# A change to a kernel

A Trainium2 kernel in raw Bass. Each change is traced through the code before it is run; then its result is given, and at the end why.

## The inputs

The reference program's inputs, by name, type and shape:

~~~text
dense_ctx: float32 [2048, 16]
ids: int32 [2048, 16]
tbl_0: float32 [1000, 256]
tbl_1: float32 [1250, 256]
tbl_2: float32 [1000, 256]
tbl_3: float32 [12500, 256]
tbl_4: float32 [1000, 256]
tbl_5: float32 [1250, 256]
tbl_6: float32 [1250, 256]
tbl_7: float32 [12500, 256]
tbl_8: float32 [1000, 256]
tbl_9: float32 [12500, 256]
tbl_10: float32 [12500, 256]
tbl_11: float32 [12500, 256]
tbl_12: float32 [1250, 256]
tbl_13: float32 [1250, 256]
tbl_14: float32 [12500, 256]
tbl_15: float32 [1250, 256]
W_top1: float32 [64, 512]
b_top1: float32 [512]
W_top2: float32 [512, 256]
b_top2: float32 [256]
W_top3: float32 [256, 1]
L0_rec_Ws: float32 [3, 16, 256]
L0_rec_bs: float32 [3, 16]
~~~

## The kernel

This version passes the check below. Parts that the changes do not touch are left out, as marked.

~~~python
from contextlib import ExitStack
import numpy as np
import concourse.bass as bass
from concourse import mybir
F32 = mybir.dt.float32
I32 = mybir.dt.int32
U32 = mybir.dt.uint32
ALU = mybir.AluOpType
ACT = mybir.ActivationFunctionType
P = 128
NF = 16
E = 256
HALVES = 2
NL = 3
NQ = 4
QF = NF // NQ
GROUPS = 4
GR = P // GROUPS
BANK = 512
BLOCK = QF * QF * P
UNITS = ((1, 0), (2, 0), (2, 1), (3, 0), (3, 1), (3, 2))
NU = len(UNITS)
PARTS = ("u0", "u1", "u2", "sq", "u3", "u4", "u5", "i0", "i1")
PAIRS = (("u0", "u1"), ("u2", "sq"), ("u3", "u4"), ("u5",), ("i0", "i1"))
LAST_PARTS = ("u0", "u1", "u2", "sq", "u3", "i0", "u4", "i1", "u5")
LAST_PAIRS = (("u0", "u1"), ("u2", "sq"), ("u3", "u4"), ("i0", "i1"), ("u5",))
NPARTS, NPAIRS = len(PARTS), len(PAIRS)
TILES = NQ * HALVES
TBANK = {(0, 0): 2, (0, 1): 2, (1, 0): 2, (1, 1): 0, (2, 0): 1, (2, 1): 2, (3, 0): 0, (3, 1): 1}
TFORMER = {(0, 0): (2, 1), (0, 1): (0, 0), (1, 0): (0, 1), (1, 1): (3, 0),
           (2, 0): (3, 1), (2, 1): (1, 0), (3, 0): (1, 1), (3, 1): (2, 0)}
FIRST_TBANK = TBANK | {(0, 0): 0, (0, 1): 1}
FIRST_TFORMER = {(1, 1): (0, 0), (2, 0): (0, 1), (2, 1): (1, 0), (3, 0): (1, 1), (3, 1): (2, 0)}
FIRST_READ = (1, 0)
WARM = {"first": 28, "second": 22, "last": 14, "tail": 10, "end": 8}
PROD_RING = 3
INTRA = 6
VECTOR_INNER = (1,)
PIECES = 2
OP = NF // PIECES
SLICES = {1: 5, 2: 6}
TURN = ("feat", "mlp_a", "mlp_b", "yt", "mlp_c")
MLP_SLOTS = ("mlp_a", "mlp_b", "mlp_c")
MLP_GROUP = 4
MLP_STEPS = 7
TAIL_GROUPS = (3, 1)
LAST_OP = 4
TAIL_MOVERS = (("scalar",) * 6 + ("vector",),
               ("scalar", "vector", "scalar", "vector", "scalar", "vector", "scalar"))
VECTOR_SUMS = {(2, 1): 4, (2, 2): 8, (1, 1): 7, (1, 2): 6}
def build(nc, tables, ids, w0t, w12t, bias0, bias12, dense, w1, b1, w2, b2, w3,
          identity, sel0, fold, y_out):
    NB = ids.shape[1] // NF
    H1, H2 = w1.shape[1], w2.shape[2]
    M1, M2 = H1 // P, H2 // P
    KH = w1.shape[0]
    ND = dense.shape[0]
    NT = NB // MLP_GROUP - 1
    LAST = NB - 1
    MC = MLP_GROUP * P
    with ExitStack() as ctx:
        def sb(name, shape, dt=F32):
            return ctx.enter_context(nc.sbuf_tensor(name, shape, dt))
        def ps(name, shape):
            return ctx.enter_context(nc.psum_tensor(name, shape, F32))
        def sem(name):
            return ctx.enter_context(nc.semaphore(name))
        x_rows = sb("x_rows", [P, 2, NF, E])
        xt = sb("xt", [P, 2, HALVES, NF, P])
        sq = sb("sq", [P, HALVES, NF * P])
        prod = sb("prod", [P, PROD_RING, HALVES, BLOCK])
# ... lines 72 to 74 left out
        yt_sb = sb("yt_sb", [P, QF, P])
        z_all = sb("z_all", [P, 2, NL, NF])
        y_last = sb("y_last", [P, QF, GROUPS, 2, LAST_OP])
        outer = sb("outer", [P, PIECES, OP, NF * NF])
        feat = sb("feat", [KH, NB * P])
# ... lines 80 to 96 left out
        t_ps = ps("t_ps", [P, 3, QF, P])
        z_ps = ps("z_ps", [P, 2, BANK])
        y_ps = ps("y_ps", [P, QF, GROUPS, 2, NF])
        turn_ps = ps("turn_ps", [P, BANK])
        zs_ps = ps("zs_ps", [P, BANK])
# ... lines 102 to 108 left out
        copied = sem("copied")
        squared = sem("squared")
        multiplied = sem("multiplied")
# ... lines 112 to 124 left out
        y_copied = sem("y_copied")
# ... lines 126 to 131 left out
        turn_moved = sem("turn_moved")
        tail_ready = sem("tail_ready")
        tail_moved = sem("tail_moved")
        stored = sem("stored")
        SETUP_LOADS = 6
        MLP_LOADS = 6
        GATHER = 16 * QF
        block = ctx.enter_context(nc.Block())
        def tile(b, q, half):
            return TILES * b + HALVES * q + half
        def pairs_of(b):
            return LAST_PAIRS if b == LAST else PAIRS
        def part(b, name):
            return NPARTS * b + (LAST_PARTS if b == LAST else PARTS).index(name)
        def tbank(b, q, half):
            return (FIRST_TBANK if b == 0 else TBANK)[q, half]
        def copies(b, q, half):
            return tile(b, q, 1 - half if (b, q) == (0, FIRST_READ[0]) else half) + 1
        def weights_of(names):
            return 1 if "sq" in names else 3 - len(names) if len(names) == 1 else 0
        def pair_no(b, k):
            return NPAIRS * b + k
        def product(b, u, half):
            return HALVES * (NU * b + u) + half
        def last_unit():
            return x_rows[:, (LAST - 1) % 2, :, :].rearrange("p (h f) e -> p h (f e)", h=HALVES)
        def unit_part(m):
            return part(m // NU, f"u{m % NU}")
        def vector_sums(b, layer):
            return VECTOR_SUMS.get((NB - b, layer), 0)
        def z_count(b, layer):
            n = 2 * NF * b + NF * layer
            return n - vector_count(b, layer)
        def vector_count(b, layer):
            return sum(n for (back, at), n in VECTOR_SUMS.items() if (NB - back, at) <= (b, layer))
        def slices(b, layer):
            return SLICES[layer] if (b, layer) < (LAST - 1, 2) else 0
        def slice_count(b, layer):
            return sum(slices(back, at) for back in range(b + 1) for at in (1, 2) if (back, at) <= (b, layer))
        def op(b):
            return LAST_OP if b == LAST else OP
        def vector_channels(b):
            return NF - LAST_OP if b == LAST else NF
        def piece(b, layer, o):
            return 2 * PIECES * b + vector_channels(b) // op(b) * (layer - 1) + o // op(b)
        def mlp_slot(frame, kind):
            t, at = divmod(frame - MLP_GROUP - 1, MLP_GROUP)
            s = MLP_SLOTS.index(kind)
            if t < 0 or frame > LAST:
                return None
# ... lines 182 to 186 left out
            if frame == LAST:
                return t, M1 + s, range(M1)
            return t, M1 + at - 2, range(M1 // 2 * s, M1 // 2 * (s + 1))
        def ends_step(frame, kind):
            at = mlp_slot(frame, kind)
            return at is not None and at[2].stop in (1, M2 if at[1] == M1 + M2 else M1)
        def has_turn(frame, kind):
            if kind == "feat":
                return 0 <= frame - 2 < NB
            if kind in MLP_SLOTS:
                return ends_step(frame, kind)
            return frame < NB
        def turn(frame, kind):
            before = sum(has_turn(f, k) for f in range(frame) for k in TURN)
            return before + sum(has_turn(frame, k) for k in TURN[:TURN.index(kind)])
        def mlp_turn(t, i):
            for frame in range(NB):
                for kind in MLP_SLOTS:
                    if ends_step(frame, kind) and mlp_slot(frame, kind)[:2] == (t, i):
                        return turn(frame, kind)
        def tail_moves(g, i, engine):
            return sum(TAIL_MOVERS[at // MLP_STEPS][at % MLP_STEPS] == engine for at in range(MLP_STEPS * g + i))
        def wait_tail_moved(waiter, g, i):
            engine = TAIL_MOVERS[g][i]
            moved = {"scalar": tail_moved, "vector": vector_moved}[engine]
            waiter.wait_ge(moved, tail_moves(g, i + 1, engine))
        def tail_bank(g, i):
            lo, hi = tail_columns(g)
            n = hi - lo
            if i == M1 + M2:
                at = 0 if g == 0 else MC - n
                return t_ps[0:1, 2, :, :].rearrange("p f s -> p (f s)")[:, at:at + n]
            if g == 0 and i < 3:
                return t_ps[:, i, :, :].rearrange("p f s -> p (f s)")[:, 0:n]
            if g == 0:
                return (z_ps[:, 0, 0:n], z_ps[:, 1, 0:n], zs_ps[:, 0:n])[i - 3]
            if i < 2:
                return t_ps[:, i, :, :].rearrange("p f s -> p (f s)")[:, 0:n]
            return (z_ps[:, 0, 0:n], z_ps[:, 1, 0:n], zs_ps[:, 0:n], turn_ps[:, 0:n])[i - 2]
        def tail_columns(g):
            first = sum(TAIL_GROUPS[:g]) * P
            return first, first + TAIL_GROUPS[g] * P
        @block.sync
        def _(sp):
# ... lines 231 to 240 left out
            sp.wait_ge(gathered[0][NQ - 1], GATHER)
            sp.dma_start(feat[KH - ND:KH, :], dense).then_inc(mlp_loaded, 16)
            sp.dma_start(w1_sb[:, :], w1).then_inc(mlp_loaded, 16)
            sp.dma_start(b1_sb[:, :], b1).then_inc(mlp_loaded, 16)
# ... lines 245 to 247 left out
            for t in range(NT):
                sp.wait_ge(turn_moved, mlp_turn(t, MLP_STEPS - 1) + 1)
                sp.dma_start(y_out[:, t * MC:(t + 1) * MC], y_row[:, :]).then_inc(stored, 16)
            for g in range(len(TAIL_GROUPS)):
# ... lines 252 to 256 left out
        def _(pool):
            def gather(b, first, last):
                if not b < NB:
                    return
                par = b % 2
                for f in range(first, last):
                    if b >= 2 and (f == first or f % QF == 0):
                        pool.wait_ge(transposed, tile(b - 2, f // QF, 1) + 1)
                    pool.indirect_dma_start(
                        out=x_rows[:, par, f, :], out_offset=None, in_=tables[f],
                        in_offset=bass.IndirectOffsetOnAxis(ap=ids_sb[:, NF * b + f:NF * b + f + 1].bitcast(U32), axis=0),
                    ).then_inc(gathered[par][f // QF], 16)
            def inner_pairs(b, pair, apart):
                pool.wait_ge(copied, tile(b, 2 * pair + 1, 1) + 1)
                pool.wait_ge(contracted, part(b - 1, f"i{pair}") + 1)
                x = xt[:, b % 2, :, 2 * pair * QF:(2 * pair + 2) * QF, :].rearrange("p h (q i) s -> p h q (i s)", i=QF)
                q = 1 if pair == 0 and b in VECTOR_INNER else 0
                for d in apart:
                    at = sum(QF - nearer for nearer in range(1, d)) * P
                    n = (QF - d) * P
                    pool.tensor_tensor(intra[:, pair, :, q:, at:at + n], x[:, :, q:, 0:n],
                                       x[:, :, q:, d * P:d * P + n], ALU.mult).then_inc(intra_done, 1)
            def multiply_last_unit(half):
                q, r = UNITS[NU - 1]
                pool.wait_ge(copied, tile(LAST, q, half) + 1)
                pool.wait_ge(transposed, tile(LAST - 1, NQ - 1, 1) + 1)
                pool.tensor_tensor(
                    last_unit()[:, half, :].rearrange("p (f g s) -> p f g s", f=QF, g=QF),
                    xt[:, LAST % 2, half, q * QF:(q + 1) * QF, :].unsqueeze(2).to_broadcast([P, QF, QF, P]),
                    xt[:, LAST % 2, half, r * QF:(r + 1) * QF, :].unsqueeze(1).to_broadcast([P, QF, QF, P]),
                    ALU.mult).then_inc(pool_multiplied, 1)
            def outer_last(layer):
                if layer == 1:
                    pool.wait_ge(y_copied, 1)
                    pool.wait_ge(z0_moved, NB)
                pool.wait_ge(z_ready, z_count(LAST, layer - 1))
                pool.wait_ge(vector_summed, vector_count(LAST, layer - 1))
                o = NF - LAST_OP
                y = y_last[:, :, :, layer - 1, :].rearrange("p f c o -> p o (f c)")
                pool.tensor_tensor(
                    outer[:, o // OP, o % OP:o % OP + LAST_OP, :].rearrange("p o (g f) -> p o g f", g=NF),
                    y.unsqueeze(2).to_broadcast([P, LAST_OP, NF, NF]),
                    z_all[:, LAST % 2, layer - 1, :].unsqueeze(1).unsqueeze(3).to_broadcast([P, LAST_OP, NF, NF]),
                    ALU.mult).then_inc(pool_outer, 1)
            pool.wait_ge(ids_first, 16)
            gather(0, 0, 2 * QF)
            gather(0, 2 * QF, 3 * QF)
            pool.wait_ge(transposed, tile(0, 1, 1) + 1)
            gather(0, 3 * QF, NF)
            pool.wait_ge(transposed, tile(0, 2, 1) + 1)
            pool.wait_ge(ids_loaded, 16)
            gather(1, 0, QF)
            pool.wait_ge(transposed, tile(0, 3, 0) + 1)
            gather(1, QF, 2 * QF)
            pool.wait_ge(transposed, tile(0, 3, 1) + 1)
            gather(1, 2 * QF, 3 * QF)
            pool.wait_ge(contracted, part(0, "u2") + 1)
            gather(1, 3 * QF, NF)
            pool.wait_ge(transposed, tile(1, 0, 1) + 1)
            gather(2, 0, QF)
            for b in range(1, NB):
                inner_pairs(b, 0, (1,))
                gather(b + 1, 4, 7)
                inner_pairs(b, 0, (2,))
                gather(b + 1, 7, 10)
                inner_pairs(b, 0, (3,))
                gather(b + 1, 10, 12)
                inner_pairs(b, 1, (1,))
                gather(b + 1, 12, 15)
                inner_pairs(b, 1, (2,))
                gather(b + 1, 15, NF)
                gather(b + 2, 0, 2)
                inner_pairs(b, 1, (3,))
                gather(b + 2, 2, 4)
            multiply_last_unit(0)
            multiply_last_unit(1)
            outer_last(1)
            outer_last(2)
        @block.vector
        def _(dve):
            def multiply(b, u):
                q, r = UNITS[u]
                par = b % 2
                m = NU * b + u
                for half in range(HALVES):
                    if (b, q, half) == (0, *FIRST_READ):
                        dve.wait_ge(transposed, tile(b, q, half) + 1)
                    else:
                        dve.wait_ge(copied, copies(b, q, half))
                    if half == 0 and m >= PROD_RING:
                        dve.wait_ge(contracted, unit_part(m - PROD_RING) + 1)
                    dve.tensor_tensor(
                        prod[:, m % PROD_RING, half, :].rearrange("p (f g s) -> p f g s", f=QF, g=QF),
                        t_ps[:, tbank(b, q, half), :, :].unsqueeze(2).to_broadcast([P, QF, QF, P]),
                        xt[:, par, half, r * QF:(r + 1) * QF, :].unsqueeze(1).to_broadcast([P, QF, QF, P]),
                        ALU.mult).then_inc(multiplied, 1)
            def inner_pairs_first(q):
                dve.wait_ge(copied, tile(0, q, 1) + 1)
                x = xt[:, 0, :, q * QF:(q + 1) * QF, :].rearrange("p h i s -> p h (i s)")
                at = 0
                for d in (1, 2, 3):
                    n = (QF - d) * P
                    dve.tensor_tensor(intra[:, q // 2, :, q % 2, at:at + n], x[:, :, 0:n], x[:, :, d * P:d * P + n],
                                      ALU.mult).then_inc(intra_first, 1)
                    at += n
            def inner_pairs_shared(b):
                if b not in VECTOR_INNER:
                    return
                dve.wait_ge(copied, tile(b, 0, 1) + 1)
                dve.wait_ge(contracted, part(b - 1, "i0") + 1)
                x = xt[:, b % 2, :, 0:QF, :].rearrange("p h i s -> p h (i s)")
                at = 0
                for d in (1, 2, 3):
                    n = (QF - d) * P
                    dve.tensor_tensor(intra[:, 0, :, 0, at:at + n], x[:, :, 0:n], x[:, :, d * P:d * P + n],
                                      ALU.mult).then_inc(intra_shared, 1)
                    at += n
            def outer_piece(b, layer, o):
# ... lines 375 to 378 left out
                if m < NF:
                    dve.wait_ge(sliced, slice_count(b, layer))
                else:
                    if layer == 1:
                        dve.wait_ge(z0_moved, b + 1)
                        dve.wait_ge(y_turned, b + 1)
                        if b == LAST:
                            dve.wait_ge(y_copied, 1)
                    dve.wait_ge(z_ready, z_count(b, layer - 1))
                    dve.wait_ge(vector_summed, vector_count(b, layer - 1))
                y = y_ps[:, :, :, layer - 1, o:o + n].rearrange("p f c o -> p o (f c)")
                dve.tensor_tensor(
                    outer[:, o // OP, o % OP:o % OP + n, :].rearrange("p o (g f) -> p o g f", g=NF)[:, :, 0:m, :],
                    y.unsqueeze(2).to_broadcast([P, n, m, NF]),
                    z_all[:, b % 2, layer - 1, 0:m].unsqueeze(1).unsqueeze(3).to_broadcast([P, n, m, NF]),
                    ALU.mult).then_inc(outer_done, 1)
            def outer_pieces(b, layer):
                for o in range(0, vector_channels(b), op(b)):
                    outer_piece(b, layer, o)
            def vector_sum(b, layer, first, last):
                dve.wait_ge(zeroed, 1)
                for o in range(first, last):
                    if o < vector_channels(b):
                        dve.wait_ge(outer_done, piece(b, layer, o) + 1)
                    else:
                        dve.wait_ge(pool_outer, layer)
                    dve.scalar_tensor_tensor(
                        outer[:, o // OP, o % OP, :], outer[:, o // OP, o % OP, :],
                        bias12_sb[:, layer - 1, o:o + 1], zeros[:, :], ALU.add, ALU.max,
                        accum_out=z_all[:, b % 2, layer, o:o + 1]).then_inc(vector_summed, 1)
            def tail_vector_move(g, i):
                lo, hi = tail_columns(g)
                src = tail_bank(g, i)
                dve.wait_ge(tail_ready, MLP_STEPS * g + i + 1)
                if i == M1 + M2:
                    dve.wait_ge(stored, 16 * NT)
                    dve.tensor_copy(y_row[:, lo:hi], src).then_inc(vector_moved, 1)
                    return
                out, bias = (h1[:, i, lo:hi], b1_sb[:, i:i + 1]) if i < M1 else (h2[:, i - M1, lo:hi], b2_sb[:, i - M1:i - M1 + 1])
                dve.tensor_scalar(out, src, bias, 0.0, ALU.add, ALU.max).then_inc(vector_moved, 1)
            dve.memset(zeros[:, :], 0.0).then_inc(zeroed, 1)
            for frame in range(LAST):
# ... lines 421 to 432 left out
                multiply(b, 4)
                multiply(b, 5)
                if b == 0:
                    inner_pairs_first(3)
                inner_pairs_shared(b)
                outer_pieces(b - 1, 2)
            multiply(LAST, 0)
            multiply(LAST, 1)
            multiply(LAST, 2)
            multiply(LAST, 3)
            outer_pieces(LAST - 1, 1)
            multiply(LAST, 4)
            vector_sum(LAST - 1, 1, 12, 16)
            outer_pieces(LAST - 1, 2)
            vector_sum(LAST - 1, 2, 8, 16)
            outer_pieces(LAST, 1)
            vector_sum(LAST, 1, 9, 16)
            outer_pieces(LAST, 2)
            vector_sum(LAST, 2, 10, 16)
            tail_vector_move(0, 6)
            tail_vector_move(1, 1)
            tail_vector_move(1, 3)
            tail_vector_move(1, 5)
        @block.scalar
        def _(act):
            def copy_tile(b, q, half):
                if not b < NB:
                    return
                act.wait_ge(transposed, tile(b, q, half) + 1)
                if (b, q, half) == (0, *FIRST_READ):
                    act.wait_ge(multiplied, product(b, 0, half) + 1)
                if (q, half) == (0, 0) and b >= 2:
                    act.wait_ge(multiplied, product(b - 1, 0, 0))
                    act.wait_ge(turn_ready, turn(b - 2, "yt") + 1)
                    if b == 2:
                        act.wait_ge(intra_first, 3 * NQ)
                    else:
                        act.wait_ge(intra_done, INTRA * (b - 2))
                    if b - 2 in VECTOR_INNER:
                        act.wait_ge(intra_shared, 3 * (VECTOR_INNER.index(b - 2) + 1))
                act.activation(xt[:, b % 2, half, q * QF:(q + 1) * QF, :], t_ps[:, tbank(b, q, half), :, :],
                               ACT.Copy).then_inc(copied, 1)
            def square(b, half):
                if half == 0:
                    act.wait_ge(copied, tile(b, 3, 1) + 1)
                    if b > 0:
                        act.wait_ge(contracted, part(b - 1, "sq") + 1)
                act.activation(sq[:, half, :], xt[:, b % 2, half, :, :].rearrange("p f s -> p (f s)"),
                               ACT.Square).then_inc(squared, 1)
            def rectify(b, k):
                if not 0 <= b < NB:
                    return
                m = pair_no(b, k)
                act.wait_ge(contracted, part(b, pairs_of(b)[k][-1]) + 1)
                if m >= 2:
                    act.wait_ge(summed, m - 1)
                n = INTRA * 2 // GROUPS * P if pairs_of(b)[k][0] == "i0" else BANK
                act.activation(relu0[:, m % 2, 0:n], z_ps[:, m % 2, 0:n], ACT.Relu,
                               bias=bias0_sb[:, :]).then_inc(rectified, 1)
            def move_zs(b):
                if not 0 <= b < NB:
                    return
                act.wait_ge(summed, pair_no(b, NPAIRS - 1) + 1)
                act.activation(zs_sb[:, :], zs_ps[:, 0:P], ACT.Copy).then_inc(zs_moved, 1)
            def move_z0(b):
                if not 0 <= b < NB:
                    return
                act.wait_ge(folded, b + 1)
                act.activation(z_all[:, b % 2, 0, :], zs_ps[:, P:P + NF], ACT.Copy).then_inc(z0_moved, 1)
            def move_yt(b):
                if not b < NB:
                    return
                act.wait_ge(turn_ready, turn(b, "yt") + 1)
                act.activation(yt_sb[:, :, :].rearrange("p f s -> p (f s)"), turn_ps[:, :],
                               ACT.Copy).then_inc(turn_moved, 1)
            def slice_outer(b, layer):
                if b < 0 or slices(b, layer) == 0:
                    return
                if layer == 1:
                    act.wait_ge(z0_moved, b + 1)
                    act.wait_ge(y_turned, b + 1)
                if layer == 2 or b > 0:
                    act.wait_ge(z_ready, z_count(b, layer - 1))
                y = y_ps[:, :, :, layer - 1, :].rearrange("p f c o -> p o (f c)")
                out = outer[:, :, :, :].rearrange("p k i (g f) -> p (k i) g f", g=NF)
                for g in range(NF - slices(b, layer), NF):
                    act.activation(out[:, :, g, :], y, ACT.Copy,
                                   scale=z_all[:, b % 2, layer - 1, g:g + 1]).then_inc(sliced, 1)
            def sum_outer(b, layer, first, last):
                if not 0 <= b < NB:
                    return
                for o in range(first, min(last, NF - vector_sums(b, layer))):
                    if o == first or o % op(b) == 0:
                        act.wait_ge(outer_done, piece(b, layer, o) + 1)
                    act.activation(outer[:, o // OP, o % OP, :], outer[:, o // OP, o % OP, :], ACT.Relu,
                                   bias=bias12_sb[:, layer - 1, o:o + 1],
                                   accum_out=z_all[:, b % 2, layer, o:o + 1]).then_inc(z_ready, 1)
            def move_feat(b):
                if not 0 <= b < NB:
                    return
                act.wait_ge(turn_ready, turn(b + 2, "feat") + 1)
                act.activation(feat[0:NL * NF, b * P:(b + 1) * P], turn_ps[0:NL * NF, 0:P],
                               ACT.Copy).then_inc(turn_moved, 1)
            def copy_y_last():
                act.wait_ge(y_turned, NB)
                act.activation(y_last[:, :, :, :, :], y_ps[:, :, :, :, NF - LAST_OP:NF], ACT.Copy).then_inc(y_copied, 1)
            def mlp_move(t, i):
                act.wait_ge(turn_ready, mlp_turn(t, i) + 1)
                if t == 0 and i == 0:
                    act.wait_ge(mlp_loaded, 16 * MLP_LOADS)
                if i < M1:
                    act.activation(h1[:, i, :], turn_ps[:, :], ACT.Relu,
                                   bias=b1_sb[:, i:i + 1]).then_inc(turn_moved, 1)
                elif i < M1 + M2:
                    act.activation(h2[:, i - M1, :], turn_ps[:, :], ACT.Relu,
                                   bias=b2_sb[:, i - M1:i - M1 + 1]).then_inc(turn_moved, 1)
                else:
                    if t > 0:
                        act.wait_ge(stored, 16 * t)
                    act.activation(y_row[:, :], turn_ps[0:1, :], ACT.Copy).then_inc(turn_moved, 1)
            def tail_move(g, i):
                lo, hi = tail_columns(g)
                src = tail_bank(g, i)
                act.wait_ge(tail_ready, MLP_STEPS * g + i + 1)
                if i < M1:
                    act.activation(h1[:, i, lo:hi], src, ACT.Relu,
                                   bias=b1_sb[:, i:i + 1]).then_inc(tail_moved, 1)
                elif i < M1 + M2:
                    act.activation(h2[:, i - M1, lo:hi], src, ACT.Relu,
                                   bias=b2_sb[:, i - M1:i - M1 + 1]).then_inc(tail_moved, 1)
                else:
                    act.activation(y_row[:, lo:hi], src, ACT.Copy).then_inc(tail_moved, 1)
            def mlp_in(frame, kind):
                if ends_step(frame, kind):
                    mlp_move(*mlp_slot(frame, kind)[:2])
# ... lines 568 to 607 left out
            rectify(LAST - 1, 4)
            sum_outer(LAST - 2, 2, 12, 16)
            copy_tile(LAST, 3, 0)
            move_zs(LAST - 1)
            move_feat(LAST - 2)
            rectify(LAST, 0)
            copy_tile(LAST, 3, 1)
            move_z0(LAST - 1)
            square(LAST, 0)
            square(LAST, 1)
            slice_outer(LAST - 1, 1)
            mlp_in(LAST, "mlp_a")
            rectify(LAST, 1)
            sum_outer(LAST - 1, 1, 0, 4)
            sum_outer(LAST - 1, 1, 4, 8)
            sum_outer(LAST - 1, 1, 8, 12)
            mlp_in(LAST, "mlp_b")
            rectify(LAST, 2)
            rectify(LAST, 3)
            sum_outer(LAST - 1, 1, 12, 16)
            sum_outer(LAST - 1, 2, 0, 4)
            rectify(LAST, 4)
            move_yt(LAST)
            move_zs(LAST)
            sum_outer(LAST - 1, 2, 4, 8)
            copy_y_last()
            move_z0(LAST)
            mlp_in(LAST, "mlp_c")
            move_feat(LAST - 1)
            sum_outer(LAST, 1, 0, 2)
            sum_outer(LAST, 1, 2, 4)
            sum_outer(LAST, 1, 4, 6)
            sum_outer(LAST, 1, 6, 8)
            tail_move(0, 0)
            sum_outer(LAST, 1, 8, 10)
            tail_move(0, 1)
            tail_move(0, 2)
            tail_move(0, 3)
            sum_outer(LAST, 2, 0, 2)
            sum_outer(LAST, 2, 2, 4)
            sum_outer(LAST, 2, 4, 6)
            sum_outer(LAST, 2, 6, 8)
            sum_outer(LAST, 2, 8, 10)
            tail_move(0, 4)
            tail_move(0, 5)
            move_feat(LAST)
            tail_move(1, 0)
            tail_move(1, 2)
# ... lines 656 to 658 left out
        def _(pe):
            def transpose_tile(b, q, half):
                if not b < NB:
                    return
                par = b % 2
                if half == 0:
                    pe.wait_ge(gathered[par][q], GATHER * (b // 2 + 1))
                fq, fhalf = FIRST_TFORMER.get((q, half), (NQ, 0)) if b == 0 else TFORMER[q, half]
                fb = b if (fq, fhalf) < (q, half) else b - 1
                if fb >= 0:
                    pe.wait_ge(copied, copies(fb, fq, fhalf))
                    if fq > 0:
                        pe.wait_ge(multiplied, product(fb, UNITS.index((fq, fq - 1)), fhalf) + 1)
                for i in range(QF):
                    mm = pe.transpose(t_ps[:, tbank(b, q, half), i, :],
                                      x_rows[:, par, q * QF + i, half * P:(half + 1) * P], ident[:, :])
                mm.then_inc(transposed, 1)
            def contract(b, name):
                if not 0 <= b < NB:
                    return
                pairs = pairs_of(b)
                k = next(i for i, names in enumerate(pairs) if name in names)
                slot = pairs[k].index(name)
                m = pair_no(b, k)
                if slot == 0 and m >= 2:
                    pe.wait_ge(rectified, m - 1)
                if name[0] == "i":
                    pair = int(name[1])
                    if b == 0:
                        pe.wait_ge(intra_first, 3 * 2 * (pair + 1))
                    else:
                        pe.wait_ge(intra_done, INTRA * (b - 1) + 3 * (pair + 1))
                    if pair == 0 and b in VECTOR_INNER:
                        pe.wait_ge(intra_shared, 3 * (VECTOR_INNER.index(b) + 1))
                    src = intra[:, pair, :, :, :].rearrange("p h q n -> p h (q n)")
                elif name == "sq":
                    pe.wait_ge(squared, HALVES * (b + 1))
                    src = sq
                elif (b, name) == (LAST, f"u{NU - 1}"):
                    pe.wait_ge(pool_multiplied, 1)
                    src = last_unit()
                else:
                    u = int(name[1])
                    pe.wait_ge(multiplied, product(b, u, 1) + 1)
                    src = prod[:, (NU * b + u) % PROD_RING, :, :]
                n = src.shape[2] // GROUPS
                for half in range(HALVES):
                    if half == 1 and (b, name) == (LAST, f"u{NU - 1}"):
                        pe.wait_ge(pool_multiplied, HALVES)
                    for j in range(GROUPS):
                        mm = pe.matmul(z_ps[j * GR:(j + 1) * GR, m % 2, 0:n], w0_sb[:, half, slot, :],
                                       src[:, half, j * n:(j + 1) * n],
                                       start=(slot == 0 and half == 0),
                                       stop=(slot == len(pairs[k]) - 1 and half == HALVES - 1))
                mm.then_inc(contracted, 1)
            def sum_pairs(b, k):
                if not 0 <= b < NB:
                    return
                m = pair_no(b, k)
                pe.wait_ge(rectified, m + 1)
                if k == 0 and b > 0:
                    pe.wait_ge(z0_moved, b)
                n = INTRA * 2 // GROUPS if pairs_of(b)[k][0] == "i0" else GROUPS
                for c in range(n):
                    mm = pe.matmul(zs_ps[c * GR:(c + 1) * GR, 0:P], sel0_sb[:, weights_of(pairs_of(b)[k]), :],
                                   relu0[:, m % 2, c * P:(c + 1) * P],
                                   start=(k == 0), stop=(k == NPAIRS - 1), skip_group_check=True)
                mm.then_inc(summed, 1)
            def fold_z0(b):
                if not 0 <= b < NB:
                    return
                pe.wait_ge(zs_moved, b + 1)
                pe.matmul(zs_ps[:, P:P + NF], zs_sb[:, :], fold_sb[:, :], start=True, stop=True).then_inc(folded, 1)
            def form_yt(b):
                if not b < NB:
                    return
                pe.wait_ge(turn_moved, turn(b, "yt"))
                pe.wait_ge(copied, tile(b, 3, 1) + 1)
                for half in range(HALVES):
                    for c in range(GROUPS):
                        mm = pe.matmul(turn_ps[c * GR:(c + 1) * GR, :], w12_sb[:, half, :],
                                       xt[:, b % 2, half, c * QF:(c + 1) * QF, :],
                                       start=(half == 0), stop=(half == HALVES - 1))
                mm.then_inc(turn_ready, 1)
            def turn_y(b):
                if not 0 <= b < NB:
                    return
                pe.wait_ge(turn_moved, turn(b, "yt") + 1)
                if b > 0:
                    pe.wait_ge(outer_done, piece(b - 1, 2, NF - 1) + 1)
                for f in range(QF):
                    mm = pe.transpose(y_ps[:, f, :, :, :].rearrange("p c l o -> p (c l o)"), yt_sb[:, f, :],
                                      ident[:, :])
                mm.then_inc(y_turned, 1)
            def form_feat(b):
                if not 0 <= b < NB:
                    return
                pe.wait_ge(turn_moved, turn(b + 2, "feat"))
                pe.wait_ge(z_ready, z_count(b, 2))
                if vector_sums(b, 2) > 0:
                    pe.wait_ge(vector_summed, vector_count(b, 2))
                pe.transpose(turn_ps[0:NL * NF, 0:P], z_all[:, b % 2, :, :].rearrange("p l o -> p (l o)"),
                             ident[:, :]).then_inc(turn_ready, 1)
            def mlp(t, i, ks):
                pe.wait_ge(turn_moved, mlp_turn(t, i))
                if t == 0 and i == 0:
                    pe.wait_ge(mlp_loaded, 16 * MLP_LOADS)
                if i < M1:
                    mm = pe.matmul(turn_ps[:, :], w1_sb[:, i * P:(i + 1) * P], feat[:, t * MC:(t + 1) * MC],
                                   start=True, stop=True)
                elif i < M1 + M2:
                    for k in ks:
                        mm = pe.matmul(turn_ps[:, :], w2_sb[:, k, (i - M1) * P:(i - M1 + 1) * P], h1[:, k, :],
                                       start=(k == 0), stop=(k == M1 - 1))
                else:
                    for k in range(M2):
                        mm = pe.matmul(turn_ps[0:1, :], w3_sb[:, k:k + 1], h2[:, k, :],
                                       start=(k == 0), stop=(k == M2 - 1))
                if i in (M1, M1 + 1) and ks.stop < M1:
                    return
                mm.then_inc(turn_ready, 1)
            def tail_h1(g, i):
                lo, hi = tail_columns(g)
                if i == 0:
                    pe.wait_ge(turn_moved, turn(LAST + 1 + g, "feat") + 1)
                if g == 0 and i == 0:
                    pe.wait_ge(multiplied, product(LAST, NU - 1, 0))
                    pe.wait_ge(rectified, pair_no(LAST, NPAIRS - 1) + 1)
                if g == 1 and i == M1 - 1:
                    wait_tail_moved(pe, 0, M1)
                pe.matmul(tail_bank(g, i), w1_sb[:, i * P:(i + 1) * P], feat[:, NT * MC + lo:NT * MC + hi],
                          start=True, stop=True).then_inc(tail_ready, 1)
            def tail_h2(g, k):
                lo, hi = tail_columns(g)
                wait_tail_moved(pe, g, k)
                if k == 0:
                    if g == 0:
                        pe.wait_ge(z0_moved, LAST + 1)
                    else:
                        wait_tail_moved(pe, 0, M1 + 1)
                for m in range(M2):
                    mm = pe.matmul(tail_bank(g, M1 + m), w2_sb[:, k, m * P:(m + 1) * P], h1[:, k, lo:hi],
                                   start=(k == 0), stop=(k == M1 - 1))
                    if k == M1 - 1:
                        mm.then_inc(tail_ready, 1)
            def tail_y(g):
                lo, hi = tail_columns(g)
                for k in range(M2):
                    wait_tail_moved(pe, g, M1 + k)
                    mm = pe.matmul(tail_bank(g, M1 + M2), w3_sb[:, k:k + 1], h2[:, k, lo:hi],
                                   start=(k == 0), stop=(k == M2 - 1))
                mm.then_inc(tail_ready, 1)
            def mlp_in(frame, kind):
                at = mlp_slot(frame, kind)
                if at is not None:
                    mlp(*at)
            def keep_warm(when):
                out = t_ps[:, 0, 0, :] if when == "last" else turn_ps[:, 0:P] if when == "end" else zs_ps[:, 0:P]
                for _ in range(WARM[when]):
                    pe.transpose(out, ident[:, :], ident[:, :])
            pe.wait_ge(ident_loaded, 16)
            keep_warm("first")
            transpose_tile(0, 0, 0)
            transpose_tile(0, 0, 1)
            keep_warm("second")
            transpose_tile(0, 1, 0)
            transpose_tile(0, 1, 1)
# ... lines 826 to 860 left out
            transpose_tile(LAST, 3, 0)
            contract(LAST - 1, "i1")
            contract(LAST, "u0")
            sum_pairs(LAST - 1, 4)
            contract(LAST, "u1")
            form_feat(LAST - 2)
            fold_z0(LAST - 1)
            transpose_tile(LAST, 3, 1)
            mlp_in(LAST, "mlp_a")
            contract(LAST, "u2")
            contract(LAST, "sq")
            contract(LAST, "u3")
            contract(LAST, "i0")
            mlp_in(LAST, "mlp_b")
            sum_pairs(LAST, 0)
            sum_pairs(LAST, 1)
            contract(LAST, "u4")
            contract(LAST, "i1")
            contract(LAST, "u5")
            sum_pairs(LAST, 2)
            form_yt(LAST)
            sum_pairs(LAST, 3)
            keep_warm("last")
            sum_pairs(LAST, 4)
            fold_z0(LAST)
            turn_y(LAST)
            mlp_in(LAST, "mlp_c")
            form_feat(LAST - 1)
            keep_warm("tail")
            tail_h1(0, 0)
            tail_h1(0, 1)
            tail_h1(0, 2)
            tail_h1(0, 3)
            tail_h2(0, 0)
            tail_h2(0, 1)
            tail_h2(0, 2)
            tail_h2(0, 3)
            keep_warm("end")
            form_feat(LAST)
            tail_y(0)
            tail_h1(1, 0)
            tail_h1(1, 1)
            tail_h1(1, 2)
            tail_h1(1, 3)
            tail_h2(1, 0)
            tail_h2(1, 1)
            tail_h2(1, 2)
            tail_h2(1, 3)
            tail_y(1)
def kernel(**inputs):
# ... lines 911 to 951 left out
    args = [nc.dram_tensor(f"in_{k}", v.shape, mybir.dt.from_np(v.dtype), kind="ExternalInput").ap()
            for k, v in arrays.items()]
    out = nc.dram_tensor("out_y", (1, n), F32, kind="ExternalOutput").ap()
# ... lines 955 to 958 left out
~~~

## The check

Each version is built for the chip and then run in the instruction-level simulator with its race detector on. The run must end, and the outputs must be finite and agree with the reference within bounds. A version can fail by a data race, a semaphore race, a deadlock, NaN or inf, wrong values, a read of memory that it has not written, or a refusal by the build. The simulator fills memory that was never written with NaN and refuses most reads of bytes that still belong to an earlier tile.

## Change 1, to the kernel above

~~~diff
--- before.py
+++ after.py
@@ -22,8 +22,8 @@
 NU = len(UNITS)
 PARTS = ("u0", "u1", "u2", "sq", "u3", "u4", "u5", "i0", "i1")
 PAIRS = (("u0", "u1"), ("u2", "sq"), ("u3", "u4"), ("u5",), ("i0", "i1"))
-LAST_PARTS = ("u0", "u1", "u2", "sq", "u3", "i0", "u4", "i1", "u5")
-LAST_PAIRS = (("u0", "u1"), ("u2", "sq"), ("u3", "u4"), ("i0", "i1"), ("u5",))
+LAST_PARTS = ("u0", "u1", "u2", "sq", "i0", "u3", "i1", "u4", "u5")
+LAST_PAIRS = (("u0", "u1"), ("u2", "sq"), ("i0", "i1"), ("u3", "u4"), ("u5",))
 NPARTS, NPAIRS = len(PARTS), len(PAIRS)
 TILES = NQ * HALVES
 TBANK = {(0, 0): 2, (0, 1): 2, (1, 0): 2, (1, 1): 0, (2, 0): 1, (2, 1): 2, (3, 0): 0, (3, 1): 1}
@@ -32,7 +32,7 @@
 FIRST_TBANK = TBANK | {(0, 0): 0, (0, 1): 1}
 FIRST_TFORMER = {(1, 1): (0, 0), (2, 0): (0, 1), (2, 1): (1, 0), (3, 0): (1, 1), (3, 1): (2, 0)}
 FIRST_READ = (1, 0)
-WARM = {"first": 28, "second": 22, "last": 14, "tail": 10, "end": 8}
+WARM = {"first": 28, "second": 22, "end": 8}
 PROD_RING = 3
 INTRA = 6
 VECTOR_INNER = (1,)
@@ -40,6 +40,7 @@
 OP = NF // PIECES
 SLICES = {1: 5, 2: 6}
 TURN = ("feat", "mlp_a", "mlp_b", "yt", "mlp_c")
+LAST_TURN = ((0, "feat"), (0, "mlp_a"), (0, "yt"), (0, "mlp_b"), (1, "feat"), (0, "mlp_c"), (2, "feat"))
 MLP_SLOTS = ("mlp_a", "mlp_b", "mlp_c")
 MLP_GROUP = 4
 MLP_STEPS = 7
@@ -47,7 +48,7 @@
 LAST_OP = 4
 TAIL_MOVERS = (("scalar",) * 6 + ("vector",),
                ("scalar", "vector", "scalar", "vector", "scalar", "vector", "scalar"))
-VECTOR_SUMS = {(2, 1): 4, (2, 2): 8, (1, 1): 7, (1, 2): 6}
+VECTOR_SUMS = {(2, 2): 4, (1, 1): 10, (1, 2): 6}
 def build(nc, tables, ids, w0t, w12t, bias0, bias12, dense, w1, b1, w2, b2, w3,
           identity, sel0, fold, y_out):
     NB = ids.shape[1] // NF
@@ -165,7 +166,7 @@
         def vector_count(b, layer):
             return sum(n for (back, at), n in VECTOR_SUMS.items() if (NB - back, at) <= (b, layer))
         def slices(b, layer):
-            return SLICES[layer] if (b, layer) < (LAST - 1, 2) else 0
+            return SLICES[layer] if b < LAST - 1 else 0
         def slice_count(b, layer):
             return sum(slices(back, at) for back in range(b + 1) for at in (1, 2) if (back, at) <= (b, layer))
         def op(b):
@@ -197,8 +198,8 @@
                 return ends_step(frame, kind)
             return frame < NB
         def turn(frame, kind):
-            before = sum(has_turn(f, k) for f in range(frame) for k in TURN)
-            return before + sum(has_turn(frame, k) for k in TURN[:TURN.index(kind)])
+            order = [(f, k) for f in range(LAST) for k in TURN] + [(LAST + past, k) for past, k in LAST_TURN]
+            return sum(has_turn(f, k) for f, k in order[:order.index((frame, kind))])
         def mlp_turn(t, i):
             for frame in range(NB):
                 for kind in MLP_SLOTS:
@@ -210,13 +211,23 @@
             engine = TAIL_MOVERS[g][i]
             moved = {"scalar": tail_moved, "vector": vector_moved}[engine]
             waiter.wait_ge(moved, tail_moves(g, i + 1, engine))
+        def outer_of(b):
+            if b < LAST:
+                return outer
+            return prod[:, (NU * LAST + 2) % PROD_RING, :, :].rearrange("p k (i n) -> p k i n", n=NF * NF)
+        def y_of(b):
+            if b < LAST:
+                return y_ps
+            return t_ps[:, TBANK[2, 1], :, :].rearrange("p f (c l o) -> p f c l o", c=GROUPS, l=2)
         def tail_bank(g, i):
             lo, hi = tail_columns(g)
             n = hi - lo
             if i == M1 + M2:
                 at = 0 if g == 0 else MC - n
-                return t_ps[0:1, 2, :, :].rearrange("p f s -> p (f s)")[:, at:at + n]
-            if g == 0 and i < 3:
+                return y_ps[0:1, :, :, :, :].rearrange("p f c l o -> p (f c l o)")[:, at:at + n]
+            if g == 0 and i == 2:
+                return y_ps[:, :, :, :, :].rearrange("p f c l o -> p (f c l o)")[:, 0:n]
+            if g == 0 and i < 2:
                 return t_ps[:, i, :, :].rearrange("p f s -> p (f s)")[:, 0:n]
             if g == 0:
                 return (z_ps[:, 0, 0:n], z_ps[:, 1, 0:n], zs_ps[:, 0:n])[i - 3]
@@ -294,7 +305,7 @@
                 o = NF - LAST_OP
                 y = y_last[:, :, :, layer - 1, :].rearrange("p f c o -> p o (f c)")
                 pool.tensor_tensor(
-                    outer[:, o // OP, o % OP:o % OP + LAST_OP, :].rearrange("p o (g f) -> p o g f", g=NF),
+                    outer_of(LAST)[:, o // OP, o % OP:o % OP + LAST_OP, :].rearrange("p o (g f) -> p o g f", g=NF),
                     y.unsqueeze(2).to_broadcast([P, LAST_OP, NF, NF]),
                     z_all[:, LAST % 2, layer - 1, :].unsqueeze(1).unsqueeze(3).to_broadcast([P, LAST_OP, NF, NF]),
                     ALU.mult).then_inc(pool_outer, 1)
@@ -314,7 +325,7 @@
             gather(1, 3 * QF, NF)
             pool.wait_ge(transposed, tile(1, 0, 1) + 1)
             gather(2, 0, QF)
-            for b in range(1, NB):
+            for b in range(1, LAST):
                 inner_pairs(b, 0, (1,))
                 gather(b + 1, 4, 7)
                 inner_pairs(b, 0, (2,))
@@ -328,7 +339,9 @@
                 gather(b + 2, 0, 2)
                 inner_pairs(b, 1, (3,))
                 gather(b + 2, 2, 4)
+            inner_pairs(LAST, 0, (1, 2, 3))
             multiply_last_unit(0)
+            inner_pairs(LAST, 1, (1, 2, 3))
             multiply_last_unit(1)
             outer_last(1)
             outer_last(2)
@@ -386,9 +399,9 @@
                             dve.wait_ge(y_copied, 1)
                     dve.wait_ge(z_ready, z_count(b, layer - 1))
                     dve.wait_ge(vector_summed, vector_count(b, layer - 1))
-                y = y_ps[:, :, :, layer - 1, o:o + n].rearrange("p f c o -> p o (f c)")
+                y = y_of(b)[:, :, :, layer - 1, o:o + n].rearrange("p f c o -> p o (f c)")
                 dve.tensor_tensor(
-                    outer[:, o // OP, o % OP:o % OP + n, :].rearrange("p o (g f) -> p o g f", g=NF)[:, :, 0:m, :],
+                    outer_of(b)[:, o // OP, o % OP:o % OP + n, :].rearrange("p o (g f) -> p o g f", g=NF)[:, :, 0:m, :],
                     y.unsqueeze(2).to_broadcast([P, n, m, NF]),
                     z_all[:, b % 2, layer - 1, 0:m].unsqueeze(1).unsqueeze(3).to_broadcast([P, n, m, NF]),
                     ALU.mult).then_inc(outer_done, 1)
@@ -403,7 +416,7 @@
                     else:
                         dve.wait_ge(pool_outer, layer)
                     dve.scalar_tensor_tensor(
-                        outer[:, o // OP, o % OP, :], outer[:, o // OP, o % OP, :],
+                        outer_of(b)[:, o // OP, o % OP, :], outer_of(b)[:, o // OP, o % OP, :],
                         bias12_sb[:, layer - 1, o:o + 1], zeros[:, :], ALU.add, ALU.max,
                         accum_out=z_all[:, b % 2, layer, o:o + 1]).then_inc(vector_summed, 1)
             def tail_vector_move(g, i):
@@ -439,14 +452,13 @@
             multiply(LAST, 0)
             multiply(LAST, 1)
             multiply(LAST, 2)
+            outer_pieces(LAST - 1, 1)
             multiply(LAST, 3)
-            outer_pieces(LAST - 1, 1)
             multiply(LAST, 4)
-            vector_sum(LAST - 1, 1, 12, 16)
             outer_pieces(LAST - 1, 2)
-            vector_sum(LAST - 1, 2, 8, 16)
+            vector_sum(LAST - 1, 2, 12, 16)
             outer_pieces(LAST, 1)
-            vector_sum(LAST, 1, 9, 16)
+            vector_sum(LAST, 1, 6, 16)
             outer_pieces(LAST, 2)
             vector_sum(LAST, 2, 10, 16)
             tail_vector_move(0, 6)
@@ -524,7 +536,7 @@
                 for o in range(first, min(last, NF - vector_sums(b, layer))):
                     if o == first or o % op(b) == 0:
                         act.wait_ge(outer_done, piece(b, layer, o) + 1)
-                    act.activation(outer[:, o // OP, o % OP, :], outer[:, o // OP, o % OP, :], ACT.Relu,
+                    act.activation(outer_of(b)[:, o // OP, o % OP, :], outer_of(b)[:, o // OP, o % OP, :], ACT.Relu,
                                    bias=bias12_sb[:, layer - 1, o:o + 1],
                                    accum_out=z_all[:, b % 2, layer, o:o + 1]).then_inc(z_ready, 1)
             def move_feat(b):
@@ -535,7 +547,7 @@
                                ACT.Copy).then_inc(turn_moved, 1)
             def copy_y_last():
                 act.wait_ge(y_turned, NB)
-                act.activation(y_last[:, :, :, :, :], y_ps[:, :, :, :, NF - LAST_OP:NF], ACT.Copy).then_inc(y_copied, 1)
+                act.activation(y_last[:, :, :, :, :], y_of(LAST)[:, :, :, :, NF - LAST_OP:NF], ACT.Copy).then_inc(y_copied, 1)
             def mlp_move(t, i):
                 act.wait_ge(turn_ready, mlp_turn(t, i) + 1)
                 if t == 0 and i == 0:
@@ -615,34 +627,34 @@
             move_z0(LAST - 1)
             square(LAST, 0)
             square(LAST, 1)
-            slice_outer(LAST - 1, 1)
             mlp_in(LAST, "mlp_a")
+            sum_outer(LAST - 1, 1, 0, 4)
+            move_yt(LAST)
             rectify(LAST, 1)
-            sum_outer(LAST - 1, 1, 0, 4)
             sum_outer(LAST - 1, 1, 4, 8)
             sum_outer(LAST - 1, 1, 8, 12)
-            mlp_in(LAST, "mlp_b")
+            copy_y_last()
+            sum_outer(LAST - 1, 1, 12, 16)
             rectify(LAST, 2)
             rectify(LAST, 3)
-            sum_outer(LAST - 1, 1, 12, 16)
-            sum_outer(LAST - 1, 2, 0, 4)
+            sum_outer(LAST - 1, 2, 0, 2)
             rectify(LAST, 4)
-            move_yt(LAST)
+            sum_outer(LAST - 1, 2, 2, 3)
             move_zs(LAST)
+            sum_outer(LAST - 1, 2, 3, 4)
+            move_z0(LAST)
             sum_outer(LAST - 1, 2, 4, 8)
-            copy_y_last()
-            move_z0(LAST)
-            mlp_in(LAST, "mlp_c")
+            sum_outer(LAST - 1, 2, 8, 12)
+            mlp_in(LAST, "mlp_b")
             move_feat(LAST - 1)
             sum_outer(LAST, 1, 0, 2)
             sum_outer(LAST, 1, 2, 4)
             sum_outer(LAST, 1, 4, 6)
-            sum_outer(LAST, 1, 6, 8)
             tail_move(0, 0)
-            sum_outer(LAST, 1, 8, 10)
             tail_move(0, 1)
             tail_move(0, 2)
             tail_move(0, 3)
+            mlp_in(LAST, "mlp_c")
             sum_outer(LAST, 2, 0, 2)
             sum_outer(LAST, 2, 2, 4)
             sum_outer(LAST, 2, 4, 6)
@@ -744,10 +756,13 @@
                 if not 0 <= b < NB:
                     return
                 pe.wait_ge(turn_moved, turn(b, "yt") + 1)
-                if b > 0:
+                if b == LAST:
+                    pe.wait_ge(copied, tile(LAST, 2, 1) + 1)
+                    pe.wait_ge(multiplied, product(LAST, 2, 1) + 1)
+                elif b > 0:
                     pe.wait_ge(outer_done, piece(b - 1, 2, NF - 1) + 1)
                 for f in range(QF):
-                    mm = pe.transpose(y_ps[:, f, :, :, :].rearrange("p c l o -> p (c l o)"), yt_sb[:, f, :],
+                    mm = pe.transpose(y_of(b)[:, f, :, :, :].rearrange("p c l o -> p (c l o)"), yt_sb[:, f, :],
                                       ident[:, :])
                 mm.then_inc(y_turned, 1)
             def form_feat(b):
@@ -813,7 +828,7 @@
                 if at is not None:
                     mlp(*at)
             def keep_warm(when):
-                out = t_ps[:, 0, 0, :] if when == "last" else turn_ps[:, 0:P] if when == "end" else zs_ps[:, 0:P]
+                out = turn_ps[:, 0:P] if when == "end" else zs_ps[:, 0:P]
                 for _ in range(WARM[when]):
                     pe.transpose(out, ident[:, :], ident[:, :])
             pe.wait_ge(ident_loaded, 16)
@@ -868,29 +883,27 @@
             transpose_tile(LAST, 3, 1)
             mlp_in(LAST, "mlp_a")
             contract(LAST, "u2")
+            form_yt(LAST)
             contract(LAST, "sq")
-            contract(LAST, "u3")
             contract(LAST, "i0")
-            mlp_in(LAST, "mlp_b")
+            turn_y(LAST)
             sum_pairs(LAST, 0)
             sum_pairs(LAST, 1)
+            contract(LAST, "u3")
+            contract(LAST, "i1")
             contract(LAST, "u4")
-            contract(LAST, "i1")
+            sum_pairs(LAST, 2)
             contract(LAST, "u5")
-            sum_pairs(LAST, 2)
-            form_yt(LAST)
             sum_pairs(LAST, 3)
-            keep_warm("last")
             sum_pairs(LAST, 4)
             fold_z0(LAST)
-            turn_y(LAST)
-            mlp_in(LAST, "mlp_c")
+            mlp_in(LAST, "mlp_b")
             form_feat(LAST - 1)
-            keep_warm("tail")
             tail_h1(0, 0)
             tail_h1(0, 1)
             tail_h1(0, 2)
             tail_h1(0, 3)
+            mlp_in(LAST, "mlp_c")
             tail_h2(0, 0)
             tail_h2(0, 1)
             tail_h2(0, 2)
~~~

### Trace

1. The diff, hunk by hunk.
   - `LAST_PARTS`, `LAST_PAIRS`: the i pair becomes pair 2 and (u3, u4) pair 3. This touches z_ps banks, `contracted` and `rectified`.
   - `WARM`: "last" and "tail" are dropped and "end" stays.
   - `LAST_TURN` and `turn`: new order of turn_ps users in the last frame.
   - `VECTOR_SUMS`, `slices`: counts of `z_ready`, `vector_summed`, `sliced`.
   - `outer_of`, `y_of`: for LAST, prod slot 2 and t_ps bank 2.
   - `tail_bank`: y_ps replaces t_ps bank 2.
   - Pool: `inner_pairs(LAST, ...)` interleaved with `multiply_last_unit`.
   - Vector, scalar and `turn_y`: new buffers, order and waits.
   - `keep_warm`: the t_ps target is dropped; "end" still writes `turn_ps[:, 0:P]`.
   - PE tail: form_yt, turn_y, mlp_b and mlp_c move.

2. Part numbering. PE now runs u0, u1, u2, sq, i0, u3, i1, u4, u5, which is `LAST_PARTS` exactly. Pairs 0, 2, 4 share one z_ps bank and 1, 3 the other. i0 waits `rectified` for pair 0, u3 for pair 1, u5 for pair 2. Groups i and (u3, u4) are open together but in different banks, so no `start` clears the other. In `sum_pairs(LAST, 2)` n = 12 // 4 = 3; groups 0 to 2 accumulate and group 3 is left alone, as the i pair fills 384 columns.

3. Does the Pool order still count right? `intra_done` gains 3 for pair 0, then 3 for pair 1, matching `INTRA * (b - 1) + 3 * (pair + 1)`. `pool_multiplied` reaches 1, then 2; `contract` waits each before its half. The removed loop trip at b = LAST had only gathers that return at `if not b < NB`.

4. Sum counts. For LAST-1 layer 1 scalar does 16. Layer 2: scalar 12, vector 4. LAST layer 1: scalar 0 to 5, vector 6 to 15. Layer 2: scalar 10, vector 6. All agree with the call lists. `slices` is 0 from LAST-1 on, and `slice_outer(LAST - 1, 1)` is removed with it. How m is set from it in outer_piece is left out.

5. New last-frame buffers. prod slot (6·LAST + 2) % 3 = 2 holds u2; u5 of LAST goes to x_rows, so nothing else claims it. A slot is 2 × 2048 floats and outer is 2 × 8 × 256, so the shape fits. Is u2 contracted before the slot is overwritten? The DVE write waits `z0_moved, b + 1`, and Pool's waits `z0_moved, NB`; those follow fold_z0(LAST), queued behind every contract and sum. That closes it.

6. t_ps bank 2 for y. `TBANK` gives (3, 0) bank 0 and (3, 1) bank 1, so (2, 1) is the last tile in bank 2. `turn_y` waits both `copied, tile(LAST, 2, 1) + 1` and `multiplied, product(LAST, 2, 1) + 1`, which cover the ACT copy and the last DVE reader. ACT reads the bank in `copy_y_last`, and DVE waits `y_copied`, so those two reads do not meet.

7. y_ps as a tail bank. Its last readers are outer_pieces(LAST-1, 2). tail_h1(0, 2) is behind form_feat(LAST-1), which waits all z sums of that frame and hence the outer pieces. tail_y(0) rewrites it after `wait_tail_moved(pe, 0, 2)` inside tail_h2(0, 2). tail_y(1) waits vector move (1, 5), which is queued after vector move (0, 6). Closed.

8. Deadlock? form_yt(LAST) needs mlp_a moved; move_yt follows sum_outer(LAST-1, 1, 0, 4), which needs DVE outer pieces issued after multiply(LAST, 2). These need move_z0(LAST-1), earlier on ACT. u3 needs multiply 3 after those pieces; outer_pieces(LAST-1, 2) needs scalar sums that precede rectify 2. outer_pieces(LAST, 1) needs sums 8 to 11 of LAST-1, which precede mlp_b on ACT. No cycle appears.

9. Turn order. PE forms feat(LAST-2), mlp_a, yt, mlp_b, feat(LAST-1), mlp_c, feat(LAST); ACT moves in the same order; `LAST_TURN` lists the same. Counts agree.

10. What does mlp_c of LAST write? Part of mlp_slot is left out. `TAIL_MOVERS` and `tail_bank` fit M1 = 4, M2 = 2. SP waits `mlp_turn(t, MLP_STEPS - 1)` for every t, including NT-1. The printed LAST return gives steps 4 and 5 to mlp_a and mlp_b, so step 6 falls to mlp_c. In `mlp` that step writes `turn_ps[0:1, :]`, and ACT reads it in `act.activation(y_row[:, :], turn_ps[0:1, :], ACT.Copy)`.

11. Who next writes turn_ps? PE now runs tail_h1(0, 0..3), mlp_c, tail_h2(0, 0..3), `keep_warm("end")`, form_feat(LAST). The warm transposes write `turn_ps[:, 0:P]`, partition 0 included, and keep_warm has no wait. form_feat(LAST) does wait for the mlp_c move, but it comes after.

12. Does an earlier PE wait cover ACT's read? tail_h1(0, 0) waits `turn(LAST + 1, "feat") + 1`; in the new order that ends at feat(LAST-1), before mlp_c. In the former order mlp_c preceded feat(LAST-1), so it was covered. The mlp_c matmul itself waits only on earlier moves. tail_h2(0, k) waits tail_moved 1 to 4 and `z0_moved, LAST + 1`. On ACT, `tail_move(0, 3)` comes immediately before `mlp_in(LAST, "mlp_c")`, so value 4 says nothing about the read.

13. So the ACT read of turn_ps[0:1, 0:512] and the warm writes into columns 0 to 127 have no order. After tail_moved reaches 4, PE has only the two matmuls of tail_h2(0, 3) before the warm-up, and ACT may meanwhile wait `stored`. Delay alone might keep them apart in time, but no semaphore does. The Trainium skill's PSUM page says a TensorE write and a ScalarE read in one bank × quadrant collide, and that the hardware does not arbitrate.

14. Weighing. Numbering, counts, y and outer relocation, and the Pool order all close on printed lines. The one open pair is `keep_warm("end")` against the mlp_c move, left behind when mlp_c moved past the wait in tail_h1(0, 0). A race detector judging order by semaphores should report it; only one judging by elapsed time might let it by. Forecast: a data race on turn_ps.

Verdict before the run: it fails with a data race (chance of passing: 9 in 100).

### Result

The version failed with a data race.

~~~text
PsumBankConflict: PSUM bank conflict (core 0): Activation READ(turn_ps) and the earlier PE WRITE(turn_ps) both use PSUM bank 6, partitions 0-31, and nothing orders them: the earlier instruction is PE instruction #2298 and engine Activation is only synchronized with PE instructions through #2287.
Prior Instruction I-6624 :  PE Matmult out=[dt.float32@turn_ps_set:[[512, 128], [1, 128]]] in=[dt.float32@ident_set:[[128, 128], [1, 128]], dt.float32@ident_set:[[128, 128], [1, 128]]] start_tensor_calc=True stop_tensor_calc=True is_transpose=True tile_size=(128, 128) tile_position=(0, 0) 
Current Instruction I-3547 : ACT Activation wait:S[stored]>=32 out=[dt.float32@y_row_set:[[512, 1], [1, 512]]] in=[dt.float32@turn_ps_set:[[512, 1], [1, 512]], 0, 1, 0] func=ActivationFunctionType.Copy  update:S[turn_moved]++1
~~~

## Trying a fix

Steps 11 to 13 found this: PE #2298 is a `keep_warm("end")` transpose, the Activation copy into `y_row` is mlp_c's move, synchronized only through #2287. Repair: warm into `t_ps` bank 0, whose reader `tail_h2(0, 0)` already awaits, instead of stalling the warm-up.

~~~diff
--- before.py
+++ after.py
@@ -829,5 +829,5 @@
                     mlp(*at)
             def keep_warm(when):
-                out = turn_ps[:, 0:P] if when == "end" else zs_ps[:, 0:P]
+                out = t_ps[:, 0, 0, :] if when == "end" else zs_ps[:, 0:P]
                 for _ in range(WARM[when]):
                     pe.transpose(out, ident[:, :], ident[:, :])
~~~

The warm transposes no longer touch bank 6. Their new bank was last read by `tail_move(0, 0)`, which `tail_h2(0, 0)` awaits, and is next written by `tail_h1(1, 0)`, later on PE with `start=True`. `form_feat(LAST)` still waits for mlp_c's move before writing `turn_ps`. No count changes. The remaining risk is a fault later in the tail that the early stop hid. Chance of passing: 90 in 100.

The patched version passed the check.

The run confirms that moving the warm-up out of `turn_ps` cures the fault in the simulator; the patched version was not run on a chip. It adds no wait, so the overlap with the mlp_c move stays. It gives up a small part of the change: `keep_warm` again has a `t_ps` target. Moving mlp_c back before `form_feat(LAST - 1)` on both engines and in `LAST_TURN`, from which the `turn_moved` and `turn_ready` counts follow, should be another mend (not run), but would undo that reordering.

## Why change 1 failed

The rule comes from the message and the Trainium skill's PSUM page: a TensorE write and a ScalarE read of one bank and quadrant need an order. Before the change, the `turn_moved` wait in `form_feat(LAST - 1)`, behind mlp_c on PE, gave it. On a chip (not run) the two may collide, or the warm-up may replace 128 of the 512 outputs before they are copied.

The trace in hindsight. The forecast was right, by the real cause: step 12 decided it, and step 13's pair is the one the message prints. Step 13 left open which access comes first; the message lists the PE write as the earlier instruction, and the `stored` wait that step 13 mentions allows that order.

Step 7 names a wait that comes too late for part of what it covers: the first matmul of `tail_y(1)` waits only for scalar move (1, 4), and what puts it after vector move (0, 6) is `tail_h2(1, 1)`, which waits for vector move (1, 1). Recounted: 12 // 4 = 3 column groups, scalar and vector shares 12 + 4, 6 + 10 and 10 + 6, prod slot 2.

The mlp_c step rested on the partly omitted `mlp_slot`, argued from `TAIL_MOVERS`, the SP wait on `mlp_turn` and the printed LAST return; the `y_row` copy in the message confirms it. That the patched version passed bears out, for the simulator, the steps that closed the outer and y relocation.

To carry over. When a call that fills a shared PSUM bank moves later on PE, check that every following writer of that bank in the same quadrants, unguarded warm-up transposes included, still stands behind a wait for the bank's reader.
